# A change to a kernel

A Trainium2 kernel in Tile. Each change is traced through the code before it is run; then its result is given, and at the end why.

## The kernel

This version passes the check below. Parts that the changes do not touch are left out, as marked.

~~~python
# ... lines 1 to 3 stand in the diff
import concourse.tile as tile
from concourse import mybir
from concourse._compat import with_exitstack
from concourse.masks import make_identity
F32 = mybir.dt.float32
F32R = mybir.dt.float32r
AF = mybir.ActivationFunctionType
ALU = mybir.AluOpType
AX = mybir.AxisListType
PSUM = bass.MemoryType.PSUM
DRAM = bass.MemoryType.DRAM
P = 128
T = 512
GROUP = 8
HEADS = 8
D = 32
QUAD = 4
KG = HEADS * D // P
EPS = 1e-5
def group_norm_scales(nc, small, psum, tag, stats, gmat, eps_t):
    out = []
    for k in range(stats.shape[1]):
        mv = small.tile([P, 2], F32, name="gn_mv")
        nc.vector.bn_aggr(mv, stats[:, k, :, :].rearrange("p a s -> p (a s)"))
        ps = psum.tile([P, T], F32, name="gn_mean_ps", tag=tag)
        nc.tensor.matmul(ps[:, 0:1], lhsT=gmat, rhs=mv[:, 0:1], start=True, stop=True)
        sc = small.tile([P, 2], F32, name="gn_sc", bufs=4)
        nc.vector.tensor_copy(sc[:, 0:1], ps[:, 0:1])
        d = small.tile([P, 1], F32, name="gn_d")
        nc.vector.tensor_sub(d, mv[:, 0:1], sc[:, 0:1])
        e = small.tile([P, 1], F32, name="gn_e")
        nc.vector.scalar_tensor_tensor(e, d, d, mv[:, 1:2], ALU.mult, ALU.add)
        ps2 = psum.tile([P, T], F32, name="gn_var_ps", tag=tag)
        nc.tensor.matmul(ps2[:, 0:1], lhsT=gmat, rhs=e, start=True, stop=True)
        sd = small.tile([P, 1], F32, name="gn_sd")
        nc.scalar.activation(sd, ps2[:, 0:1], AF.Sqrt, bias=eps_t)
        nc.vector.reciprocal(sc[:, 1:2], sd)
        out.append(sc)
    return out
class Slots:
    def __init__(self):
        self.now = 0
        self.waiting = []
    def start(self, slot, gen):
        self.waiting.append([slot, gen])
    def run(self):
        for entry in list(self.waiting):
            if entry[0] <= self.now:
                try:
                    entry[0] = self.now + (next(entry[1]) or 1)
# ... lines 54 to 64 stand in the diff
    KD = DI // P
    R = w["W_dtT"].shape[0]
    NP = w["W_xpT"].shape[1]
    N = (NP - R) // 2
    HID = w["W1T"].shape[1]
# ... lines 70 to 91 stand in the diff
        return t
    def load_vec(name, src, k):
        t = wp.tile([P, k], F32, name=name)
        nc.sync.dma_start(t, src.rearrange("(k p) -> p k", p=P))
        return t
    gamma = load_vec("gamma", w["gamma"], KC)
    beta = load_vec("beta", w["beta"], KC)
    w_in = load_rows("w_in", w["W_inT"], KC)
    conv_w = wp.tile([P, KD, TAPS], F32, name="conv_w")
    nc.sync.dma_start(conv_w, w["conv_w"].rearrange("(k p) o t -> p k (o t)", p=P))
    conv_b = load_vec("conv_b", w["conv_b"], KD)
    w_xp = load_rows("w_xp", w["W_xpT"], KD)
    b_dt = load_vec("b_dt", w["b_dt"], KD)
# ... lines 105 to 111 stand in the diff
    b_1 = load_vec("b_1", w["b1"], KH)
    w_2 = load_rows("w_2", w["W2T"], KH)
    b_2 = load_vec("b_2", w["b2"], KC)
# ... lines 115 to 453 stand in the diff
        self.v = pool.tile([groups, P, L // P, P], F32, name="v_dram")
        self.x = pool.tile([groups, P, L], F32, name="x_dram")
    def image(self, b):
        return self.x[b * KG : (b + 1) * KG].rearrange("g c t -> (g c) t")
def load_stack(nc, dst, src, which):
    src = src.rearrange("s c h t -> s c (h t)")
    dst = dst.rearrange("p h t -> p (h t)").bitcast(F32)
    for i in range(2):
        if which:
            nc.sync.dma_start(dst[2 * i * D : 2 * (i + 1) * D, :], src.rearrange("s c x -> (s c) x"))
        else:
            for j in range(2):
                nc.sync.dma_start(dst[(2 * i + j) * D : (2 * i + j + 1) * D, :], src[i])
@with_exitstack
def attention_block(ctx, tc, b, stats, consts, w, out, scratch, range_t):
    nc = tc.nc
    ident, gmat, _, eps_t = consts
    C, L = out.shape
    KC = C // P
    NT = L // T
# ... lines 474 to 476 left out
    wp = ctx.enter_context(tc.tile_pool(name=f"l1w{b}", bufs=1))
    ps_s = ctx.enter_context(tc.tile_pool(name=f"l1pss{b}", bufs=2, space=PSUM))
    ps_a = ctx.enter_context(tc.tile_pool(name=f"l1psa{b}", bufs=1, space=PSUM))
    ps_2 = ctx.enter_context(tc.tile_pool(name=f"l1ps2{b}", bufs=1, space=PSUM))
    ps_o = ctx.enter_context(tc.tile_pool(name=f"l1pso{b}", bufs=1, space=PSUM))
# ... lines 482 to 486 left out
    p1 = ctx.enter_context(tc.tile_pool(name=f"l1p1{b}", bufs=1))
    p2 = ctx.enter_context(tc.tile_pool(name=f"l1p2{b}", bufs=2))
    kp = ctx.enter_context(tc.tile_pool(name=f"l1k{b}", bufs=NT + 1))
    ep = ctx.enter_context(tc.tile_pool(name=f"l1e{b}", bufs=6))
    keys = {}
# ... lines 492 to 503 left out
        with tc.tile_pool(name=f"l1p{b}", bufs=2) as pp:
# ... lines 505 to 528 left out
                halves = pp.tile([P, 2, KC, T], F32R, name="halves")
# ... lines 530 to 573 left out
    tiles = {}
# ... lines 575 to 601 left out
    def values(s):
        i, c = divmod(s, NC)
        g = i // NT
        if c == 0:
            tiles[i].po = ps_o.tile([P, T], F32, name="po")
        for h in range(4):
            nc.tensor.matmul(
                tiles[i].po[h * D : (h + 1) * D, :],
                lhsT=v[:, c, g * P + h * D : g * P + (h + 1) * D],
                rhs=todo[s].e[h // 2][:, h % 2, :],
                start=(c == 0),
                stop=(c == NC - 1),
            )
        del todo[s]
# ... lines 616 to 620 left out
            tile_.acc = ps_a.tile([P, 2, T], F32, name="acc")
# ... lines 622 to 625 left out
        acc, acc_p = tile_.acc, tile_.acc_p
# ... lines 627 to 642 left out
        acc = p1.tile([P, 3, T], F32, name="acc_sb")
        nc.vector.tensor_copy(acc[:, 0:2, :], d.acc)
        nc.vector.tensor_add(acc[:, 2, :], d.acc_2, d.acc_p[:, 0, :])
        po = p1.tile([P, T], F32, name="po_sb")
# ... lines 647 to 650 left out
        ps = ps_2.tile([P, T], F32, name="sums_ps", tag="a2")
# ... lines 652 to 657 left out
        nc.scalar.activation(res, res, AF.Identity, bias=b_qkv[:, 2 * KC + g : 2 * KC + g + 1])
        yield
        at = b * KG * NT + i
# ... lines 661 to 671 left out
    with tc.manual_schedule():
        logits(0)
        s = 0
        while s <= S or side.waiting:
# ... lines 676 to 698 left out
    ps = ctx.enter_context(tc.tile_pool(name="range_ps", bufs=1, space=PSUM))
# ... lines 700 to 714 left out
def attention_any_range(ctx, tc, consts, w, out, scratch):
    nc = tc.nc
    ident = consts[0]
    groups, _, L = scratch.x.shape
    B, C, _ = out.shape
    NT = L // T
# ... lines 721 to 723 left out
    p1 = ctx.enter_context(tc.tile_pool(name="g1", bufs=1))
    p2 = ctx.enter_context(tc.tile_pool(name="g2", bufs=2))
    ps = ctx.enter_context(tc.tile_pool(name="gps", bufs=2, space=PSUM))
# ... lines 727 to 731 left out
    with tc.For_i(0, groups, 1) as g:
# ... lines 733 to 737 left out
        bias = p1.tile([P, 1], F32, name="g_bias")
        nc.vector.tensor_copy(bias, bv.rearrange("p b g -> p (b g)")[:, bass.ds(g, 1)])
        with tc.For_i(0, NT, 1) as t:
# ... lines 741 to 745 left out
            for h in range(4):
# ... lines 747 to 764 left out
                po = ps.tile([2 * D, T], F32, name="g_po", bufs=1)
# ... lines 766 to 773 left out
                r = p2.tile([D, T], F32, name="g_r")
                nc.vector.reciprocal(r, po[D : 2 * D, :])
                nc.vector.tensor_mul(o[h * D : (h + 1) * D, :], po[0:D, :], r)
            nc.vector.scalar_tensor_tensor(o, o, bias, x, ALU.add, ALU.add)
            nc.sync.dma_start(out[bass.ds(g, 1), :, bass.ds(t * T, T)].rearrange("o c t -> (o c) t"), o)
@with_exitstack
def conv_preact_kernel(ctx: ExitStack, tc: tile.TileContext, x: bass.AP, w: dict, out: bass.AP):
    nc = tc.nc
    B, C, L = x.shape
    KC = C // P
    NT = L // T
    const = ctx.enter_context(tc.tile_pool(name="const", bufs=1))
    ident = const.tile([P, P], F32, name="ident")
    make_identity(nc, ident)
    gmat = const.tile([P, P], F32, name="gmat")
    nc.sync.dma_start(gmat, w["group_mean"])
    lnmat = const.tile([P, P], F32, name="lnmat")
    nc.vector.memset(lnmat, 1.0 / C)
    eps_t = const.tile([P, 1], F32, name="eps_t")
    nc.vector.memset(eps_t, EPS)
# ... lines 794 to 810 stand in the diff
def kernel(**inputs):
    import concourse.bacc as bacc
    import numpy as np
    from concourse.bass_utils import run_bass_kernel_spmd
    given = {n: np.asarray(a) for n, a in inputs.items()}
    B, C, H, W = given["x"].shape
    arrays = {"x": given["x"].reshape(B, C, H * W)}
    for name in ("gamma", "beta", "conv_w", "conv_b", "b_dt", "D", "b1", "b2"):
        arrays[name] = given[f"L0_conv_{name}"]
    for name in ("W_in", "W_xp", "W_dt", "W_out", "W1", "W2"):
        arrays[f"{name}T"] = given[f"L0_conv_{name}"].T
    arrays["qkv_wT"] = given["L1_conv_qkv_w"].T
    arrays["qkv_b"] = given["L1_conv_qkv_b"]
    qkv = np.arange(3 * C).reshape(3 * KG, 4, D)
    qkv[: 2 * KG] = qkv[: 2 * KG].transpose(0, 2, 1).reshape(2 * KG, 4, D)
    for name in ("qkv_wT", "qkv_b"):
        arrays[name] = arrays[name][..., qkv.reshape(-1)]
    arrays["group_mean"] = np.kron(np.eye(P // GROUP), np.ones((GROUP, GROUP))).astype(np.float32) / GROUP
    A_log = given["L0_conv_A_log"]
    R, (DI, N) = given["L0_conv_W_dt"].shape[1], A_log.shape
    arrays["A_log"] = A_log.reshape(-1, P // QUAD, QUAD, N // QUAD, QUAD).transpose(1, 4, 0, 2, 3).reshape(P, -1)
    arrays["sum4"] = np.kron(np.eye(P // QUAD), np.ones((QUAD, 1))).astype(np.float32)
    order = np.arange(P).reshape(P // QUAD, QUAD).T.reshape(-1)
# ... lines 834 to 837 left out
    pick = np.zeros((64 + R + 2 * N, N // QUAD, P // QUAD, QUAD), np.float32)
# ... lines 839 to 852 left out
~~~

## The check

Each version is built for the chip and then run in the instruction-level simulator with its race detector on. The run must end, and the outputs must be finite and agree with the reference within bounds. A version can fail by a data race, a semaphore race, a deadlock, NaN or inf, wrong values, a read of memory that it has not written, or a refusal by the build. The simulator fills memory that was never written with NaN and refuses most reads of bytes that still belong to an earlier tile. Tile gives a tile its slot at its first write; tiles of one tag take their slots in the order in which the code first writes them, while other ready work may be reordered; a deadlock over slots is found when the kernel is built.

## Change 1, to the kernel above

~~~diff
--- before.py
+++ after.py
@@ -1,3 +1,4 @@
+import heapq
 import math
 from contextlib import ExitStack
 import concourse.bass as bass
@@ -54,11 +55,148 @@
                 except StopIteration:
                     self.waiting.remove(entry)
         self.now += 1
+class Ring:
+    def __init__(self, pool, shape, name, bufs, dtype=F32, free=False):
+        self.make = lambda: pool.tile(shape, dtype, name=name, tag=name, bufs=bufs)
+        self.bufs, self.free = bufs, free
+        self.asked = 0
+        self.given = []
+class Buf:
+    def __init__(self, ring=None, parts=1, tile=None):
+        self.ring, self.parts, self.tile = ring, parts, tile
+        self.left, self.free, self.given = 0, 0.0, False
+    def __getitem__(self, part):
+        return (self, part)
+class Plan:
+    HANDOVER = 0.2
+    TABLE = 1.3
+    TABLES = {"exp": "natural_log_exp_and_others", "gelu": "gelu_and_others", "silu": "silu_and_others"}
+    class Task:
+        pass
+    def __init__(self, nc):
+        self.nc = nc
+        self.tasks = []
+        self.writer, self.readers = {}, {}
+    @staticmethod
+    def keys(items):
+        for item in items:
+            if isinstance(item, Buf):
+                for part in range(item.parts):
+                    yield item, part
+            else:
+                yield item
+    def add(self, engine, due, cost, emit, reads=(), writes=(), tables=(), lands=0.0):
+        task = Plan.Task()
+        task.engine, task.due, task.cost, task.emit = engine, due, cost, emit
+        task.tables, task.lands, task.at = tables, lands, len(self.tasks)
+        deps = set()
+        reads, writes = list(self.keys(reads)), list(self.keys(writes))
+        for key in reads:
+            deps.add(self.writer.get(key))
+        for key in writes:
+            deps.add(self.writer.get(key))
+            deps.update(self.readers.get(key, ()))
+        for key in reads:
+            self.readers.setdefault(key, []).append(task)
+        for key in writes:
+            self.writer[key], self.readers[key] = task, []
+        deps -= {None, task}
+        task.deps, task.behind = len(deps), []
+        task.ready, task.start = 0.0, None
+        for dep in deps:
+            dep.behind.append(task)
+        task.bufs = list({id(b): b for b, _ in reads + writes}.values())
+        for buf in task.bufs:
+            if buf.ring and not buf.left:
+                buf.turn = buf.ring.asked
+                buf.ring.asked += 1
+            buf.left += 1
+        self.tasks.append(task)
+    def room(self, task, now):
+        for buf in task.bufs:
+            ring = buf.ring
+            if not ring or buf.given:
+                continue
+            if not ring.free and len(ring.given) < buf.turn:
+                return False
+            if len(ring.given) >= ring.bufs:
+                old = ring.given[-ring.bufs]
+                if old.left or old.free > now:
+                    return False
+        return True
+    def order(self):
+        waiting = {}
+        for task in self.tasks:
+            waiting.setdefault(task.engine, [])
+            if not task.deps:
+                waiting[task.engine].append(task)
+        free = dict.fromkeys(waiting, 0.0)
+        times, now = [0.0], 0.0
+        table = None
+        out = []
+        dues = sorted(self.tasks, key=lambda task: task.due)
+        oldest = 0
+        while len(out) < len(self.tasks):
+            now = heapq.heappop(times)
+            while times and times[0] <= now:
+                heapq.heappop(times)
+            for engine, tasks in waiting.items():
+                if free[engine] > now:
+                    continue
+                while dues[oldest].start is not None and oldest + 1 < len(dues):
+                    oldest += 1
+                best = None
+                for task in tasks:
+                    if task.ready <= now and task.due <= dues[oldest].due + HORIZON:
+                        rank = (task.due + (SWITCH if task.tables and table not in task.tables else 0), task.at)
+                        if (best is None or rank < best[0]) and self.room(task, now):
+                            best = rank, task
+                if best is None:
+                    continue
+                task = best[1]
+                tasks.remove(task)
+                out.append(task)
+                task.table = None
+                end = now + task.cost
+                if task.tables and table not in task.tables:
+                    table = task.table = task.tables[0]
+                    end += self.TABLE
+                task.start = now
+                free[engine] = end
+                done = end + task.lands
+                heapq.heappush(times, end)
+                heapq.heappush(times, now)
+                task.new = [buf for buf in task.bufs if buf.ring and not buf.given]
+                for buf in task.new:
+                    buf.ring.given.append(buf)
+                    buf.given = True
+                for buf in task.bufs:
+                    buf.left -= 1
+                    buf.free = max(buf.free, done + self.HANDOVER)
+                    if not buf.left:
+                        heapq.heappush(times, buf.free)
+                for other in task.behind:
+                    other.deps -= 1
+                    other.ready = max(other.ready, done + (0 if other.engine == engine else self.HANDOVER))
+                    if not other.deps:
+                        waiting[other.engine].append(other)
+                        heapq.heappush(times, other.ready)
+        return out
+    def issue(self):
+        for task in self.order():
+            if task.table:
+                self.nc.scalar.preload_act_table_set(self.TABLES[task.table])
+            for buf in task.new:
+                buf.tile = buf.ring.make()
+            task.emit()
+SWITCH = 4
+HORIZON = 24
 @with_exitstack
-def mamba_block(ctx, tc, b, x, stats_in, stats_out, consts, w, out):
+def mamba_stage(ctx, tc, xs, stats_out, consts, w, outs):
     nc = tc.nc
     ident, gmat, lnmat, eps_t = consts
-    C, L = x.shape
+    IMAGES = len(xs)
+    C, L = xs[0].shape
     KC = C // P
     NT = L // T
     DI = w["conv_w"].shape[0]
@@ -70,22 +208,47 @@
     KH = HID // P
     TAPS = w["conv_w"].shape[2]
     HALO = TAPS - 1
-    PAIRS = KD // 2
     NQ = N // QUAD
+    PQ = P // QUAD
     LOW = 64
     NS = LOW + NP
-    wp = ctx.enter_context(tc.tile_pool(name=f"l0w{b}", bufs=1))
-    p1 = ctx.enter_context(tc.tile_pool(name=f"l0p1{b}", bufs=1))
-    p2 = ctx.enter_context(tc.tile_pool(name=f"l0p2{b}", bufs=2))
-    p3 = ctx.enter_context(tc.tile_pool(name=f"l0p3{b}", bufs=3))
-    rowp = ctx.enter_context(tc.tile_pool(name=f"l0r{b}", bufs=NQ))
-    drp = ctx.enter_context(tc.tile_pool(name=f"l0dr{b}", bufs=2, space=DRAM))
-    ps_y = ctx.enter_context(tc.tile_pool(name=f"l0psy{b}", bufs=1, space=PSUM))
-    ps_d = ctx.enter_context(tc.tile_pool(name=f"l0psd{b}", bufs=1, space=PSUM))
-    ps_a = ctx.enter_context(tc.tile_pool(name=f"l0psa{b}", bufs=2, space=PSUM))
-    ps_bn = ctx.enter_context(tc.tile_pool(name=f"l0psbn{b}", bufs=1, space=PSUM))
-    ps_f = ctx.enter_context(tc.tile_pool(name=f"l0psf{b}", bufs=2, space=PSUM))
-    ps_b = ctx.enter_context(tc.tile_pool(name=f"l0psb{b}", bufs=1, space=PSUM))
+    wp = ctx.enter_context(tc.tile_pool(name="l0w", bufs=1))
+    sb = ctx.enter_context(tc.tile_pool(name="l0s", bufs=2))
+    dr = ctx.enter_context(tc.tile_pool(name="l0d", bufs=2, space=DRAM))
+    ps = ctx.enter_context(tc.tile_pool(name="l0ps", bufs=2, space=PSUM))
+    def ring(name, bufs, n=1, pool=None, rows=P, dtype=F32, free=False):
+        return Ring(pool or sb, [rows, T] if n == 1 else [rows, n, T], name, bufs, dtype, free)
+    mm = ring("mm", 3, pool=ps, free=True)
+    r_yn, r_u, r_z = ring("yn", 3, KC), ring("u", KD + 1), ring("z", KD)
+    r_xm = Ring(sb, [P, HALO + T], "xm", 3)
+    r_tmp = ring("tmp", 3, free=True)
+    r_lw, r_dt = ring("lw", 2), ring("dt", 2)
+    r_dtr, r_dtur = ring("dt_rep", 4, 2), ring("dtu_rep", 4, 2)
+    r_b, r_c = ring("b", NQ), ring("c", NQ)
+    r_da0, r_da1 = ring("da0", 3), ring("da1", 2, pool=ps)
+    r_bn, r_dbu1 = ring("bn", 2, pool=ps), ring("dbu1", 3)
+    r_h, r_y = ring("h", 5, 2), ring("y", 1, pool=ps)
+    r_proj, r_bc = ring("proj", 2, rows=NS, dtype=F32R), ring("bc", 1, rows=NP)
+    r_hid, r_xb = ring("hid", 1, KH), ring("x_back", 1, KC)
+    r_gn = Ring(sb, [P, 8], "gn", 2)
+    plan = Plan(nc)
+    add = plan.add
+    def image_tile(x, t):
+        return x.rearrange("(k p) l -> p k l", p=P)[:, :, bass.ts(t, T)]
+    stats_in = [wp.tile([P, KC, NT, nc.vector.BN_STATS_DIM], F32, name=f"stats_in{b}") for b in range(IMAGES)]
+    stats_bufs = [Buf(parts=KC * NT, tile=s) for s in stats_in]
+    def first(b, t, due):
+        xt = Buf(r_h)
+        add("SP", due, 0.8, lambda: nc.sync.dma_start(xt.tile, image_tile(xs[b], t)), [], [xt], lands=3.0)
+        for k in range(KC):
+            add(
+                "DVE",
+                due,
+                0.7,
+                lambda k=k: nc.vector.bn_stats(stats_in[b][:, k, t, :], xt.tile[:, k, :]),
+                [xt],
+                [stats_bufs[b][k * NT + t]],
+            )
     def load_rows(name, src, k):
         t = wp.tile([P, k, src.shape[1]], F32, name=name)
         nc.sync.dma_start(t, src.rearrange("(k p) f -> p k f", p=P))
@@ -105,7 +268,7 @@
     d_vec = load_vec("d_vec", w["D"], KD)
     neg_a = wp.tile([P, KD, QUAD, NQ], F32, name="neg_a")
     nc.sync.dma_start(neg_a, w["A_log"].rearrange("p (k j q) -> p k j q", k=KD, j=QUAD))
-    sum4 = wp.tile([P, P // QUAD], F32, name="sum4")
+    sum4 = wp.tile([P, PQ], F32, name="sum4")
     nc.sync.dma_start(sum4, w["sum4"])
     w_out = load_rows("w_out", w["W_outT"], KD)
     w_1 = load_rows("w_1", w["W1T"], KC)
@@ -115,339 +278,328 @@
     nc.scalar.activation(neg_a, neg_a, AF.Exp)
     nc.vector.tensor_scalar_mul(neg_a, neg_a, -1.0)
     diag_d = wp.tile([P, KD, P], F32, name="diag_d")
-    perm = p1.tile([P, P], F32, name="perm", tag="bc")
+    perm = r_yn.make()[:, 0, 0:P]
     nc.sync.dma_start(perm, w["perm"])
     for k in range(KD):
         nc.vector.tensor_scalar_mul(diag_d[:, k, :], perm, d_vec[:, k : k + 1])
-    nc.vector.tensor_scalar_mul(conv_w, conv_w, 0.5)
-    nc.vector.tensor_scalar_mul(conv_b, conv_b, 0.5)
-    nc.vector.tensor_scalar_mul(w_out, w_out, 0.5)
+    taps = wp.tile([P, KD, TAPS, P], F32, name="taps")
+    for k in range(KD):
+        for j in range(TAPS):
+            nc.vector.tensor_scalar_mul(taps[:, k, j, :], ident, conv_w[:, k, j : j + 1])
     w_dt = wp.tile([NS, 2, DI], F32R, name="w_dt")
     nc.gpsimd.memset(w_dt.bitcast(F32), 0.0)
-    w_dt32 = p1.tile([R, DI], F32, name="w_dt32", tag="x_back")
+    pick = wp.tile([NS, NQ, P], F32R, name="pick")
+    w_dt32 = r_yn.make()[:R, 0, :]
     nc.sync.dma_start(w_dt32, w["W_dtT"])
     for row in (0, LOW):
         rows = slice(row, row + R)
         nc.vector.tensor_copy(w_dt[rows, 0, :], w_dt32)
         nc.vector.tensor_sub(w_dt[rows, 1, :], w_dt32, w_dt[rows, 0, :].bitcast(F32))
-    pick32 = p1.tile([NS, NQ, P], F32, name="pick32", tag="hid")
-    nc.sync.dma_start(pick32, w["pick"].rearrange("r (q p) -> r q p", p=P))
-    pick = wp.tile([NS, NQ, P], F32R, name="pick")
-    nc.vector.tensor_copy(pick, pick32)
-    state = wp.tile([P, KD, QUAD, NQ], F32, name="state")
+    pick32 = r_yn.make()[:NS, 0, :]
+    nc.sync.dma_start(pick32, w["pick"])
+    nc.vector.tensor_copy(pick.rearrange("r q p -> r (q p)"), pick32)
+    for _ in range(r_proj.bufs):
+        nc.gpsimd.memset(r_proj.make().bitcast(F32), 0.0)
+    state = wp.tile([P, IMAGES, KD, QUAD, NQ], F32, name="state")
     nc.vector.memset(state, 0.0)
-    halo = wp.tile([P, KD, HALO], F32, name="halo")
+    halo = wp.tile([P, IMAGES, KD, HALO], F32, name="halo")
     nc.vector.memset(halo, 0.0)
-    projs = []
-    for i in range(2):
-        t = wp.tile([NS, T], F32R, name=f"projs{i}")
-        nc.gpsimd.memset(t.bitcast(F32), 0.0)
-        projs.append(t)
-    gn = group_norm_scales(nc, p2, ps_f, "mm", stats_in, gmat, eps_t)
-    gn_bias = []
-    for k in range(KC):
-        t = wp.tile([P, 1], F32, name=f"gn_bias{k}")
-        nc.vector.scalar_tensor_tensor(t, gn[k][:, 0:1], -1.0, gn[k][:, 1:2], ALU.mult, ALU.mult)
-        gn_bias.append(t)
+    state_buf = Buf(parts=IMAGES * KD * QUAD * NQ, tile=state)
+    halo_buf = Buf(parts=IMAGES * KD, tile=halo)
+    scales = wp.tile([P, IMAGES, KC, 2], F32, name="scales")
+    scales_buf = Buf(parts=IMAGES * KC, tile=scales)
     def matmul(out, pairs):
         for i, (lhsT, rhs) in enumerate(pairs):
             nc.tensor.matmul(out, lhsT=lhsT, rhs=rhs, start=(i == 0), stop=(i == len(pairs) - 1))
-    def mm_tile(pool):
-        return pool.tile([P, T], F32, name="mm", tag="mm")
-    def image_tile(x, t):
-        return x.rearrange("(k p) l -> p k l", p=P)[:, :, bass.ts(t, T)]
+    def group_norm(b, k, due):
+        s = Buf(r_gn)
+        p1, p2 = Buf(mm), Buf(mm)
+        out = scales_buf[b * KC + k]
+        def aggregate():
+            nc.vector.bn_aggr(s.tile[:, 0:2], stats_in[b][:, k, :, :].rearrange("p a s -> p (a s)"))
+        def spread():
+            nc.vector.tensor_copy(s.tile[:, 2:3], p1.tile[:, 0:1])
+            nc.vector.tensor_sub(s.tile[:, 3:4], s.tile[:, 0:1], s.tile[:, 2:3])
+            nc.vector.scalar_tensor_tensor(
+                s.tile[:, 4:5], s.tile[:, 3:4], s.tile[:, 3:4], s.tile[:, 1:2], ALU.mult, ALU.add
+            )
+        def root():
+            nc.scalar.activation(s.tile[:, 5:6], p2.tile[:, 0:1], AF.Ln, bias=eps_t)
+            nc.scalar.activation(scales[:, b, k, 1:2], s.tile[:, 5:6], AF.Exp, scale=-0.5)
+        def shift():
+            nc.vector.scalar_tensor_tensor(
+                scales[:, b, k, 0:1], s.tile[:, 2:3], -1.0, scales[:, b, k, 1:2], ALU.mult, ALU.mult
+            )
+        add("DVE", due, 0.4, aggregate, [stats_bufs[b][k * NT + t] for t in range(NT)], [s])
+        add("PE", due, 0.4, lambda: matmul(p1.tile[:, 0:1], [(gmat, s.tile[:, 0:1])]), [s], [p1])
+        add("DVE", due, 0.6, spread, [p1], [s])
+        add("PE", due, 0.4, lambda: matmul(p2.tile[:, 0:1], [(gmat, s.tile[:, 4:5])]), [s], [p2])
+        add("ACT", due, 0.6, root, [p2], [s, out], ("exp",))
+        add("DVE", due, 0.2, shift, [s], [out])
     class Tile:
-        def __init__(self):
-            self.b, self.c, self.dt_rep, self.dtu_rep = [], [], {}, {}
+        pass
+    tiles = [Tile() for _ in range(IMAGES * NT)]
+    STEPS = KD * NQ * 2
+    def front(i):
+        b, t = divmod(i, NT)
+        d = tiles[i]
+        due = i * STEPS
+        yn = d.yn = Buf(r_yn, KC)
+        def norm(k):
+            y = yn.tile[:, k, :]
+            nc.scalar.activation(y, y, AF.Identity, bias=scales[:, b, k, 0:1], scale=scales[:, b, k, 1:2])
+        add("SP", due - 46, 0.8, lambda: nc.sync.dma_start(yn.tile, image_tile(xs[b], t)), [], [yn], lands=4.0)
+        for k in range(KC):
+            add("ACT", due - 41, 0.75, lambda k=k: norm(k), [yn[k], scales_buf[b * KC + k]], [yn[k]])
+        mean = Buf(mm)
+        add("PE", due - 40, 1.8, lambda: matmul(mean.tile, [(lnmat, yn.tile[:, k, :]) for k in range(KC)]), [yn], [mean])
+        sq = [Buf(r_tmp) for _ in range(KC)]
+        var = Buf(mm)
+        for k in range(KC):
+            def centre(k=k):
+                nc.vector.tensor_sub(yn.tile[:, k, :], yn.tile[:, k, :], mean.tile)
+            add("DVE", due - 39, 0.7, centre, [mean], [yn[k]])
+            square = lambda k=k: nc.scalar.activation(sq[k].tile, yn.tile[:, k, :], AF.Square)
+            add("ACT", due - 38, 0.65, square, [yn[k]], [sq[k], var] if k == 0 else [sq[k]])
+        def rstd():
+            nc.scalar.activation(var.tile, var.tile, AF.Ln, bias=eps_t)
+            nc.scalar.activation(var.tile, var.tile, AF.Exp, scale=-0.5)
+        add("PE", due - 37, 1.9, lambda: matmul(var.tile, [(lnmat, s.tile) for s in sq]), sq, [var])
+        add("ACT", due - 36, 1.25, rstd, [], [var], ("exp",))
+        for k in range(KC):
+            def scale(k=k):
+                y = yn.tile[:, k, :]
+                nc.vector.scalar_tensor_tensor(y, y, gamma[:, k : k + 1], var.tile, ALU.mult, ALU.mult)
+            def shift(k=k):
+                y = yn.tile[:, k, :]
+                nc.scalar.activation(y, y, AF.Identity, bias=beta[:, k : k + 1])
+            add("DVE", due - 35, 0.75, scale, [var], [yn[k]])
+            add("ACT", due - 34, 0.75, shift, [], [yn[k]])
+        d.u = [Buf(r_u) for _ in range(KD)]
+        for k in range(KD):
+            conv(d, b, k, due - 33 + 4 * k)
+        pp, bc = Buf(mm), Buf(r_bc)
+        proj = d.proj = Buf(r_proj)
+        d.bc = Buf(parts=1)
+        def project():
+            matmul(pp.tile[:NP, :], [(w_xp[:, k, :], d.u[k].tile) for k in range(KD)])
+        def halves():
+            nc.vector.tensor_sub(proj.tile[LOW:NS, :], pp.tile[:NP, :], proj.tile[:NP, :].bitcast(F32))
+        def store_bc():
+            d.bc.tile = dr.tile([2 * N, T], F32, name="bc_dram")
+            nc.sync.dma_start(d.bc.tile, bc.tile[R:NP, :])
+        add("PE", due - 14, 3.6, project, d.u, [pp, proj, bc])
+        add("ACT", due - 13, 0.6, lambda: nc.scalar.copy(proj.tile[:NP, :], pp.tile[:NP, :]), [pp], [proj])
+        add("ACT", due - 13, 0.6, lambda: nc.scalar.copy(bc.tile, pp.tile[:NP, :]), [pp], [bc])
+        add("SP", due - 12, 0.8, store_bc, [bc], [d.bc], lands=2.0)
+        add("DVE", due - 12, 0.7, halves, [pp, proj], [proj])
+        d.dt, d.dtu = [None] * KD, [None] * KD
+        for k in range(KD):
+            softplus(d, k, due - 12 + 3 * k + (4 if k else 0))
+    def conv(d, b, k, due):
+        px, pc, xm = Buf(mm), Buf(mm), Buf(r_xm, 2)
+        h = halo_buf[b * KD + k]
+        def project():
+            matmul(px.tile, [(w_in[:, c, bass.ts(k, P)], d.yn.tile[:, c, :]) for c in range(KC)])
+        def convolve():
+            matmul(pc.tile, [(taps[:, k, j, :], xm.tile[:, j : j + T]) for j in range(TAPS)])
+        def silu():
+            nc.scalar.activation(d.u[k].tile, pc.tile, AF.Silu, bias=conv_b[:, k : k + 1])
+        add("PE", due, 1.8, project, [d.yn], [px, xm])
+        add("POOL", due, 0.2, lambda: nc.gpsimd.tensor_copy(xm.tile[:, 0:HALO], halo[:, b, k, :]), [h], [xm[0]])
+        add("ACT", due + 1, 0.6, lambda: nc.scalar.copy(xm.tile[:, HALO:], px.tile), [px], [xm[1]])
+        add("POOL", due + 2, 0.2, lambda: nc.gpsimd.tensor_copy(halo[:, b, k, :], xm.tile[:, T:]), [xm], [h])
+        add("PE", due + 2, 3.6, convolve, [xm], [pc, d.u[k]])
+        add("ACT", due + 4, 0.6, silu, [pc], [d.u[k]], ("silu",))
+    def softplus(d, k, due):
+        pd, dt, lw, w1 = Buf(mm), Buf(r_dt), Buf(r_lw), Buf(r_tmp)
+        bias = b_dt[:, k : k + 1]
+        d.dt[k], d.dtu[k] = Buf(), Buf()
+        def exps():
+            nc.scalar.activation(dt.tile, pd.tile, AF.Relu, bias=bias)
+            nc.scalar.activation(pd.tile, pd.tile, AF.Abs, bias=bias)
+            nc.scalar.activation(pd.tile, pd.tile, AF.Exp, scale=-1.0)
+        def logs():
+            nc.scalar.activation(lw.tile, pd.tile, AF.Ln, bias=1.0)
+            nc.scalar.activation(w1.tile, pd.tile, AF.Identity, bias=1.0)
+        def rest():
+            nc.vector.scalar_tensor_tensor(w1.tile, w1.tile, -1.0, pd.tile, ALU.add, ALU.subtract)
+        def store(buf, src, name):
+            buf.tile = dr.tile([P, T], F32, name=name, bufs=2 * KD)
+            nc.sync.dma_start(buf.tile, src.tile)
+        add("PE", due, 0.8, lambda: matmul(pd.tile, [(w_dt[:, i, bass.ts(k, P)], d.proj.tile) for i in range(2)]), [d.proj], [pd, dt, lw])
+        add("ACT", due + 1, 1.95, exps, [], [pd, dt], ("exp",))
+        add("ACT", due + 1, 1.2, logs, [pd], [lw, w1], ("exp",))
+        add("DVE", due + 2, 0.7, rest, [pd], [w1])
+        add("POOL", due + 3, 1.27, lambda: nc.gpsimd.tensor_sub(lw.tile, lw.tile, w1.tile), [w1], [lw])
+        add("POOL", due + 3, 1.27, lambda: nc.gpsimd.tensor_add(dt.tile, dt.tile, lw.tile), [lw], [dt])
+        add("SP", due + 3.5, 0.8, lambda: store(d.dt[k], dt, "dt_dram"), [dt], [d.dt[k]], lands=2.0)
+        add("POOL", due + 3.5, 1.27, lambda: nc.gpsimd.tensor_mul(lw.tile, dt.tile, d.u[k].tile), [dt, d.u[k]], [lw])
+        add("SP", due + 4, 0.8, lambda: store(d.dtu[k], lw, "dtu_dram"), [lw], [d.dtu[k]], lands=2.0)
+    def gate(d, k, due):
+        pz, z = Buf(mm), Buf(r_z)
+        d.z.append(z)
+        def project():
+            matmul(pz.tile, [(w_in[:, c, bass.ds(DI + k * P, P)], d.yn.tile[:, c, :]) for c in range(KC)])
+        add("PE", due, 1.8, project, [d.yn], [pz, z])
+        add("ACT", due + 1, 0.6, lambda: nc.scalar.activation(z.tile, pz.tile, AF.Silu), [pz], [z], ("silu",))
+    def back(i):
+        b, t = divmod(i, NT)
+        d = tiles[i]
+        due = (i + 1) * STEPS + 3
+        yn = d.yn
+        for m in range(KC):
+            po = Buf(mm)
+            def project(k, po=po, m=m):
+                nc.tensor.matmul(
+                    po.tile, lhsT=w_out[:, k, bass.ts(m, P)], rhs=d.z[k].tile, start=(k == 0), stop=(k == KD - 1)
+                )
+            for k in range(0, KD, 2):
+                reads = d.z if k == 0 else d.z[k : k + 2]
+                add("PE", due + 2 * m, 1.9, lambda k=k, project=project: (project(k), project(k + 1)), reads, [po])
+            add(
+                "DVE",
+                due + 2 * m + 1,
+                0.7,
+                lambda m=m, po=po: nc.vector.tensor_add(yn.tile[:, m, :], yn.tile[:, m, :], po.tile),
+                [po],
+                [yn[m]],
+            )
+        hid = Buf(r_hid, KH)
+        xt = Buf(r_xb, KC)
+        add("SP", due + 6, 0.8, lambda: nc.sync.dma_start(xt.tile, image_tile(xs[b], t)), [], [xt], lands=4.0)
+        for f in range(KH):
+            ph = Buf(mm)
+            def up(f=f, ph=ph):
+                matmul(ph.tile, [(w_1[:, c, bass.ts(f, P)], yn.tile[:, c, :]) for c in range(KC)])
+            def gelu(f=f, ph=ph):
+                nc.scalar.activation(hid.tile[:, f, :], ph.tile, AF.Gelu, bias=b_1[:, f : f + 1])
+            add("PE", due + 5 + 1.5 * f, 1.9, up, [yn], [ph, hid] if f == 0 else [ph])
+            add("ACT", due + 6 + 1.5 * f, 0.7, gelu, [ph], [hid[f]], ("gelu",))
+        for m in range(KC):
+            acc = Buf(mm)
+            def down(f, acc=acc, m=m):
+                if f == 0:
+                    nc.tensor.matmul(acc.tile, lhsT=ident, rhs=yn.tile[:, m, :], start=True, stop=False)
+                for f in (f, f + 1):
+                    nc.tensor.matmul(
+                        acc.tile, lhsT=w_2[:, f, bass.ts(m, P)], rhs=hid.tile[:, f, :], start=False, stop=(f == KH - 1)
+                    )
+            for f in range(0, KH, 2):
+                reads = [hid, yn[m]] if f == 0 else [hid[f], hid[f + 1]]
+                add("PE", due + 19 + 4 * m + f / 2, 2.7 if f == 0 else 1.8, lambda f=f, down=down: down(f), reads, [acc])
+            def end(m=m, acc=acc):
+                x = xt.tile[:, m, :]
+                nc.vector.scalar_tensor_tensor(x, acc.tile, b_2[:, m : m + 1], x, ALU.add, ALU.add)
+                nc.vector.bn_stats(stats_out[b][:, m, t, :], x)
+            add("DVE", due + 24 + 4 * m, 1.45, end, [acc], [xt[m]])
+        add("SP", due + 29, 0.8, lambda: nc.sync.dma_start(image_tile(outs[b], t), xt.tile), [xt], [], lands=3.0)
     class Step:
-        def __init__(self):
-            self.da = [None, None]
-    tiles = [Tile() for _ in range(NT)]
-    LEAD_STEPS, LEAD = 4, 6
-    def front(t):
-        d = tiles[t]
-        yn = d.yn = p3.tile([P, KC, T], F32, name="yn")
-        nc.sync.dma_start(yn, image_tile(x, t))
-        yield 3
-        for k in range(KC):
-            nc.scalar.activation(
-                yn[:, k, :], yn[:, k, :], AF.Identity, bias=gn_bias[k], scale=gn[k][:, 1:2]
-            )
-        yield
-        mean = mm_tile(ps_f)
-        matmul(mean, [(lnmat, yn[:, k, :]) for k in range(KC)])
-        yield
-        for k in range(KC):
-            nc.vector.tensor_sub(yn[:, k, :], yn[:, k, :], mean)
-        yield
-        sq = [p3.tile([P, T], F32, name="sq", tag="th", bufs=4) for _ in range(KC)]
-        for k in range(KC):
-            nc.scalar.activation(sq[k], yn[:, k, :], AF.Square)
-        yield 3
-        var = mm_tile(ps_f)
-        matmul(var, [(lnmat, sq[k]) for k in range(KC)])
-        nc.scalar.preload_act_table_set("natural_log_exp_and_others")
-        nc.scalar.activation(var, var, AF.Ln, bias=eps_t)
-        nc.scalar.activation(var, var, AF.Exp, scale=-0.5)
-        yield
-        for k in range(KC):
-            nc.vector.scalar_tensor_tensor(
-                yn[:, k, :], yn[:, k, :], gamma[:, k : k + 1], var, ALU.mult, ALU.mult
-            )
-        yield
-        for k in range(KC):
-            nc.scalar.activation(yn[:, k, :], yn[:, k, :], AF.Identity, bias=beta[:, k : k + 1])
-        yield
-        u = d.u = [p3.tile([P, 2, T], F32, name="u") for _ in range(PAIRS)]
-        parts = Slots()
-        for k, at in enumerate((0, 2, 5, 7)):
-            parts.start(at, conv(d, k))
-        while parts.waiting:
-            parts.run()
-            yield
-        pp = mm_tile(ps_f)
-        for k in range(KD):
-            nc.tensor.matmul(
-                pp[:NP, :], lhsT=w_xp[:, k, :], rhs=u[k // 2][:, k % 2, :], start=(k == 0), stop=(k == KD - 1)
-            )
-            if k == 1:
-                yield
-        proj = d.proj = projs[t % 2]
-        nc.scalar.copy(proj[:NP, :], pp[:NP, :])
-        bc = p1.tile([NP, T], F32, name="bc")
-        nc.scalar.copy(bc, pp[:NP, :])
-        d.bc = drp.tile([2 * N, T], F32, name="bc_dram")
-        nc.sync.dma_start(d.bc, bc[R:NP, :])
-        yield
-        nc.vector.tensor_sub(proj[LOW:NS, :], pp[:NP, :], proj[:NP, :].bitcast(F32))
-        yield
-        d.dt, d.dtu = [], []
-        parts = Slots()
-        for k in range(KD):
-            parts.start(2 * k, softplus(d, k))
-        while parts.waiting:
-            parts.run()
-            yield
-    def conv(d, k):
-        px = mm_tile(ps_f)
-        matmul(px, [(w_in[:, c, bass.ts(k, P)], d.yn[:, c, :]) for c in range(KC)])
-        xm = p3.tile([P, HALO + T], F32, name="xm")
-        nc.gpsimd.tensor_copy(xm[:, 0:HALO], halo[:, k, :])
-        nc.scalar.copy(xm[:, HALO:], px)
-        nc.scalar.activation(px, px, AF.Identity, bias=conv_b[:, k : k + 1], scale=conv_w[:, k, HALO : HALO + 1])
-        yield
-        nc.gpsimd.tensor_copy(halo[:, k, :], xm[:, T:])
-        for j in range(HALO):
-            nc.vector.scalar_tensor_tensor(px, xm[:, j : j + T], conv_w[:, k, j : j + 1], px, ALU.mult, ALU.add)
-            if j == 0:
-                yield
-        yield
-        th = p3.tile([P, T], F32, name="th", tag="th", bufs=4)
-        nc.scalar.activation(th, px, AF.Tanh)
-        yield
-        nc.vector.scalar_tensor_tensor(d.u[k // 2][:, k % 2, :], th, 1.0, px, ALU.add, ALU.mult)
-    def softplus(d, k):
-        pd = mm_tile(ps_f)
-        matmul(pd, [(w_dt[:, i, bass.ts(k, P)], d.proj) for i in range(2)])
-        bias = b_dt[:, k : k + 1]
-        dt = p2.tile([P, T], F32, name="dt")
-        if k == 0:
-            nc.scalar.preload_act_table_set("natural_log_exp_and_others")
-        nc.scalar.activation(dt, pd, AF.Relu, bias=bias)
-        nc.scalar.activation(pd, pd, AF.Abs, bias=bias)
-        nc.scalar.activation(pd, pd, AF.Exp, scale=-1.0)
-        lw = p2.tile([P, T], F32, name="sp_l")
-        nc.scalar.activation(lw, pd, AF.Ln, bias=1.0)
-        w1 = p3.tile([P, T], F32, name="sp_w", tag="th", bufs=4)
-        nc.scalar.activation(w1, pd, AF.Identity, bias=1.0)
-        yield 2
-        nc.vector.scalar_tensor_tensor(w1, w1, -1.0, pd, ALU.add, ALU.subtract)
-        yield
-        nc.gpsimd.tensor_sub(lw, lw, w1)
-        nc.gpsimd.tensor_add(dt, dt, lw)
-        d.dt.append(drp.tile([P, T], F32, name="dt_dram", bufs=2 * KD))
-        nc.sync.dma_start(d.dt[k], dt)
-        dtu = p2.tile([P, T], F32, name="dtu")
-        nc.gpsimd.tensor_mul(dtu, dt, d.u[k // 2][:, k % 2, :])
-        d.dtu.append(drp.tile([P, T], F32, name="dtu_dram", bufs=2 * KD))
-        nc.sync.dma_start(d.dtu[k], dtu)
-    def gate(d, k):
-        d.z.append(p2.tile([P, T], F32, name="z", bufs=KD + 1))
-        pz = mm_tile(ps_b)
-        matmul(pz, [(w_in[:, c, bass.ds(DI + k * P, P)], d.yn[:, c, :]) for c in range(KC)])
-        th = p3.tile([P, T], F32, name="th_z", tag="th", bufs=4)
-        nc.scalar.activation(th, pz, AF.Tanh, scale=0.5)
-        yield
-        nc.vector.scalar_tensor_tensor(d.z[k], th, 1.0, pz, ALU.add, ALU.mult)
-    def back(t):
-        d = tiles[t]
-        yn, z = d.yn, d.z
-        for m in range(KC):
-            po = mm_tile(ps_b)
-            for k in range(KD):
-                nc.tensor.matmul(
-                    po,
-                    lhsT=w_out[:, k, bass.ts(m, P)],
-                    rhs=z[k],
-                    start=(k == 0),
-                    stop=(k == KD - 1),
-                )
-                if k % 2:
-                    yield
-            nc.vector.tensor_add(yn[:, m, :], yn[:, m, :], po)
-            yield
-        hid = p1.tile([P, KH, T], F32, name="hid")
-        xt = p1.tile([P, KC, T], F32, name="x_back")
-        nc.sync.dma_start(xt, image_tile(x, t))
-        for f in range(KH):
-            ph = mm_tile(ps_b)
-            matmul(ph, [(w_1[:, c, bass.ts(f, P)], yn[:, c, :]) for c in range(KC)])
-            nc.scalar.activation(hid[:, f, :], ph, AF.Gelu, bias=b_1[:, f : f + 1])
-            yield 3 if f == 1 else 1
-        nc.gpsimd.tensor_add(xt, xt, yn)
-        yield 5
-        for m in range(KC):
-            acc = mm_tile((ps_b, ps_f)[m])
-            for f in range(KH):
-                nc.tensor.matmul(
-                    acc, lhsT=w_2[:, f, bass.ts(m, P)], rhs=hid[:, f, :], start=(f == 0), stop=(f == KH - 1)
-                )
-                if f % 2:
-                    yield
-            slots.start(slots.now + 1, finish(t, xt, acc, m))
-    def finish(t, xt, acc, m):
-        nc.vector.scalar_tensor_tensor(xt[:, m, :], acc, b_2[:, m : m + 1], xt[:, m, :], ALU.add, ALU.add)
-        nc.vector.bn_stats(stats_out[:, m, t, :], xt[:, m, :])
-        if m == KC - 1:
-            nc.sync.dma_start(image_tile(out, t), xt)
-        yield
-    STEPS = KD * NQ * 2
-    LAG = 3
-    BUSY = (4, 10, 15, 21, 24, 26, 28, 30)
+        pass
     steps = {}
     def where(g):
-        t, r = divmod(g, STEPS)
+        i, r = divmod(g, STEPS)
         k, r = divmod(r, NQ * 2)
-        return t, k, r // 2, r % 2 * 2
+        return i, k, r // 2, r % 2 * 2
     def pooled(g):
-        return g % STEPS not in BUSY
-    def load_row(t, name, qd, at):
-        row = rowp.tile([P, T], F32, name=name)
-        src = tiles[t].bc[at + qd * QUAD : at + (qd + 1) * QUAD, :]
-        nc.sync.dma_start(row, src.partition_broadcast(P // QUAD))
+        return g % 4 != 3
+    def load_rep(g, name, src, ring_):
+        i, k, _, quarter = where(g)
+        rep = Buf(ring_, 2)
+        def load():
+            rows = src.tile.rearrange("(c j) t -> c (j t)", j=QUAD)[:, quarter * T : (quarter + 2) * T]
+            nc.sync.dma_start(rep.tile, rows.unsqueeze(1).to_broadcast([PQ, QUAD, 2 * T]))
+        add("SP", g - 7, 0.8, load, [src], [rep], lands=4.5)
+        return rep
+    def load_row(g, ring_, at):
+        i, _, qd, _ = where(g)
+        row = Buf(ring_)
+        def load():
+            src = tiles[i].bc.tile[at + qd * QUAD : at + (qd + 1) * QUAD, :]
+            nc.sync.dma_start(row.tile, src.partition_broadcast(PQ))
+        add("SP", g - 5, 0.8, load, [tiles[i].bc], [row], lands=4.0)
         return row
-    def load_rep(src, name, quarter, bufs):
-        rep = p2.tile([P, 2, T], F32, name=name, bufs=bufs)
-        rows = src.rearrange("(c j) t -> c (j t)", j=QUAD)[:, quarter * T : (quarter + 2) * T]
-        nc.sync.dma_start(rep, rows.unsqueeze(1).to_broadcast([P // QUAD, QUAD, 2 * T]))
-        return rep
-    def loads(s):
-        t, k, qd, quarter = where(s + 6)
-        if qd == 0 and t < NT:
-            d = tiles[t]
-            d.dtu_rep[k, quarter] = load_rep(d.dtu[k], "dtu_rep", quarter, 4)
-            d.dt_rep[k, quarter] = load_rep(d.dt[k], "dt_rep", quarter, 4)
-        for ahead, rows, at in ((6, "b", 0), (4, "c", N)):
-            t, k, qd, quarter = where(s + ahead)
-            if k == 0 and quarter == 0 and t < NT:
-                getattr(tiles[t], rows).append(load_row(t, rows, qd, at))
-    def broadcast_b(g):
-        t, k, qd, quarter = where(g)
+    def step(g):
+        i, k, qd, quarter = where(g)
+        b = i // NT
+        d = tiles[i]
+        s = steps[g] = Step()
+        if qd == 0:
+            d.dtu_rep[quarter] = load_rep(g, "dtu_rep", d.dtu[k], r_dtur)
+            d.dt_rep[quarter] = load_rep(g, "dt_rep", d.dt[k], r_dtr)
+        if k == 0 and quarter == 0:
+            d.b.append(load_row(g, r_b, 0))
+            d.c.append(load_row(g, r_c, N))
+        dt, dtu, rows_b, rows_c = d.dt_rep[quarter], d.dtu_rep[quarter], d.b[qd], d.c[qd]
+        states = [((b * KD + k) * QUAD + quarter + j) * NQ + qd for j in range(2)]
+        da = [Buf(r_da0), Buf(r_da1)]
+        bn, dbu1 = Buf(r_bn), Buf(r_dbu1)
+        h = s.h = Buf(r_h, 2)
+        def decay(j):
+            scale = neg_a[:, k, quarter + j, qd : qd + 1]
+            nc.scalar.activation(da[j].tile, dt.tile[:, j, :], AF.Exp, scale=scale)
+        def broadcast_b():
+            matmul(bn.tile, [(pick[:, qd, :], d.proj.tile)])
+        def times_b(engine, out, j, rows):
+            engine.tensor_mul(out.tile, dtu.tile[:, j, :], rows.tile)
+        def scan(j):
+            dbu = dbu1 if j else bn
+            initial = state[:, b, k, quarter + j, qd : qd + 1]
+            nc.vector.tensor_tensor_scan(h.tile[:, j, :], da[j].tile, dbu.tile, initial, ALU.mult, ALU.add)
+        def keep():
+            nc.scalar.copy(state[:, b, k, quarter : quarter + 2, qd : qd + 1], h.tile[:, :, T - 1 : T])
+        def times_c():
+            nc.gpsimd.tensor_tensor(h.tile, h.tile, rows_c.tile.unsqueeze(1).to_broadcast([P, 2, T]), ALU.mult)
+        for j in range(2):
+            add("ACT", g - 6 + j, 0.71, lambda j=j: decay(j), [dt[j]], [da[j]], ("exp",))
+        add("PE", g - 6, 0.4, broadcast_b, [d.proj], [bn])
+        if pooled(g):
+            add("POOL", g - 6, 1.27, lambda: times_b(nc.gpsimd, dbu1, 1, rows_b), [dtu[1], rows_b], [dbu1])
+        else:
+            add("DVE", g, 0.7, lambda: times_b(nc.vector, dbu1, 1, bn), [dtu[1], bn], [dbu1])
+        add("DVE", g, 0.7, lambda: times_b(nc.vector, bn, 0, bn), [dtu[0]], [bn])
+        for j, dbu in ((1, dbu1), (0, bn)):
+            add("DVE", g, 1.27, lambda j=j: scan(j), [da[j], dbu, state_buf[states[j]]], [h[j]])
+        add("ACT", g - 6, 0.25, keep, [h], [state_buf[at] for at in states])
+        add("POOL", g - 4, 2.36, times_c, [rows_c], [h])
         if quarter == 0:
-            bn = ps_bn.tile([P, T], F32, name="bn")
-            nc.tensor.matmul(bn, lhsT=pick[:, qd, :], rhs=tiles[t].proj, start=True, stop=True)
-            tiles[t].bn = bn
-    def decay(g, j):
-        t, k, qd, quarter = where(g)
-        da = (ps_a if j else p2).tile([P, T], F32, name=f"da{j}", **({} if j else {"bufs": 3}))
-        scale = neg_a[:, k, quarter + j, qd : qd + 1]
-        nc.scalar.activation(da, tiles[t].dt_rep[k, quarter][:, j, :], AF.Exp, scale=scale)
-        steps[g].da[j] = da
-    def times_b(g):
-        t, k, qd, quarter = where(g)
-        s = steps[g]
-        s.dbu1 = p3.tile([P, T], F32, name="dbu1")
-        if pooled(g):
-            nc.gpsimd.tensor_mul(s.dbu1, tiles[t].dtu_rep[k, quarter][:, 1, :], tiles[t].b[qd])
-    def scan(g):
-        t, k, qd, quarter = where(g)
-        s = steps[g]
-        d = tiles[t]
-        dtu = d.dtu_rep[k, quarter]
-        dbu0 = ps_d.tile([P, T], F32, name="dbu0")
-        if not pooled(g):
-            nc.vector.tensor_mul(s.dbu1, dtu[:, 1, :], d.bn)
-        nc.vector.tensor_mul(dbu0, dtu[:, 0, :], d.bn)
-        h = s.h = p3.tile([P, 2, T], F32, name="h", bufs=LAG + 2)
-        for j, dbu in ((1, s.dbu1), (0, dbu0)):
-            initial = state[:, k, quarter + j, qd : qd + 1]
-            nc.vector.tensor_tensor_scan(h[:, j, :], s.da[j], dbu, initial, ALU.mult, ALU.add)
-    def times_c(g):
-        t, k, qd, quarter = where(g)
-        h = steps[g].h
-        nc.gpsimd.tensor_copy(state[:, k, quarter : quarter + 2, qd : qd + 1], h[:, :, T - 1 : T])
-        nc.gpsimd.tensor_tensor(h, h, tiles[t].c[qd].unsqueeze(1).to_broadcast([P, 2, T]), ALU.mult)
-    def add_up(g):
-        t, k, qd, quarter = where(g)
-        d = tiles[t]
+            return
         if qd == 0:
-            d.y = ps_y.tile([P, T], F32, name="y")
-            nc.tensor.matmul(d.y, lhsT=diag_d[:, k, :], rhs=d.u[k // 2][:, k % 2, :], start=True, stop=False)
-        for j in range(QUAD):
-            nc.tensor.matmul(
-                d.y[j * (P // QUAD) : (j + 1) * (P // QUAD), :],
-                lhsT=sum4,
-                rhs=steps[g + j // 2].h[:, j % 2, :],
-                start=False,
-                stop=(qd == NQ - 1),
-            )
+            d.y = Buf(r_y)
+        y = d.y
+        pair = [steps.pop(g - 1), steps.pop(g)]
+        def add_up():
+            if qd == 0:
+                nc.tensor.matmul(y.tile, lhsT=diag_d[:, k, :], rhs=d.u[k].tile, start=True, stop=False)
+            for j in range(QUAD):
+                nc.tensor.matmul(
+                    y.tile[j * PQ : (j + 1) * PQ, :],
+                    lhsT=sum4,
+                    rhs=pair[j // 2].h.tile[:, j % 2, :],
+                    start=False,
+                    stop=(qd == NQ - 1),
+                )
+        add("PE", g - 3, 1.9 if qd == 0 else 1.1, add_up, [s.h for s in pair] + ([d.u[k]] if qd == 0 else []), [y])
         if qd == NQ - 1:
-            slots.start(slots.now, times_z(d, k))
-        del steps[g], steps[g + 1]
-    def times_z(d, k):
-        nc.vector.tensor_mul(d.z[k], d.y, d.z[k])
-        yield
-    slots = Slots()
+            add("DVE", g + 2.5, 0.7, lambda: nc.vector.tensor_mul(d.z[k].tile, y.tile, d.z[k].tile), [y], [d.z[k]])
+    for b in range(IMAGES):
+        for t in range(NT):
+            first(b, t, -60 + 10 * b)
+    for b in range(IMAGES):
+        for k in range(KC):
+            group_norm(b, k, -48 + 10 * b)
+    front(0)
+    for i, d in enumerate(tiles):
+        d.z, d.b, d.c, d.dt_rep, d.dtu_rep = [], [], [], {}, {}
+        if i + 1 < len(tiles):
+            front(i + 1)
+        for k in range(KD):
+            gate(d, k, i * STEPS + 8 * k - 1)
+            for g in range(NQ * 2):
+                step(i * STEPS + k * NQ * 2 + g)
+        back(i)
     with tc.manual_schedule():
-        for _ in front(0):
-            pass
-        G = NT * STEPS
-        def ahead(g):
-            loads(g)
-            if 0 <= g + 2 < G:
-                steps[g + 2] = Step()
-                decay(g + 2, 0)
-                times_b(g + 2)
-        for g in range(-6, 0):
-            ahead(g)
-            if 0 <= g + 2:
-                decay(g + 2, 1)
-        broadcast_b(0)
-        for t in range(NT):
-            d = tiles[t]
-            d.z = []
-            for k, at in enumerate((1, 11, 19, 22)):
-                slots.start(t * STEPS + at, gate(d, k))
-            slots.start((t + 1) * STEPS + 3, back(t))
-            if t + 1 < NT:
-                gen = front(t + 1)
-                if t == 0:
-                    for _ in range(LEAD_STEPS):
-                        next(gen)
-                slots.start(t * STEPS - (LEAD if t > 0 else 0), gen)
-        while slots.waiting or slots.now <= G + LAG:
-            g = slots.now
-            if g < G:
-                ahead(g)
-                scan(g)
-                times_c(g)
-            slots.run()
-            if g + 2 < G:
-                decay(g + 2, 1)
-            if g + 1 < G:
-                broadcast_b(g + 1)
-            if g % 2 and LAG <= g < G + LAG:
-                add_up(g - LAG)
+        plan.issue()
 class Scratch:
     def __init__(self, pool, groups, L):
         self.qk = pool.tile([groups, 2, L // T, 2, D, 4, T], F32, name="qk_dram")
@@ -794,17 +946,10 @@
     consts = (ident, gmat, lnmat, eps_t)
     scratch = Scratch(ctx.enter_context(tc.tile_pool(name="scratch", bufs=1, space=DRAM)), B * KG, L)
     range_t = const.tile([P, 2, B * KG * NT], F32, name="range_t")
+    stats1 = [const.tile([P, KC, NT, nc.vector.BN_STATS_DIM], F32, name=f"stats1{b}") for b in range(B)]
+    mamba_stage(tc, [x[b] for b in range(B)], stats1, consts, w, [scratch.image(b) for b in range(B)])
     for b in range(B):
-        stats0 = const.tile([P, KC, NT, nc.vector.BN_STATS_DIM], F32, name=f"stats0{b}")
-        stats1 = const.tile([P, KC, NT, nc.vector.BN_STATS_DIM], F32, name=f"stats1{b}")
-        with tc.tile_pool(name=f"first{b}", bufs=4) as pool:
-            for t in range(NT):
-                xt = pool.tile([P, KC, T], F32, name="x_first")
-                nc.sync.dma_start(xt, x[b].rearrange("(k p) l -> p k l", p=P)[:, :, bass.ts(t, T)])
-                for k in range(KC):
-                    nc.vector.bn_stats(stats0[:, k, t, :], xt[:, k, :])
-        mamba_block(tc, b, x[b], stats0, stats1, consts, w, scratch.image(b))
-        attention_block(tc, b, stats1, consts, w, out[b], scratch, range_t)
+        attention_block(tc, b, stats1[b], consts, w, out[b], scratch, range_t)
     flag = out_of_range(tc, range_t)
     with tc.If(flag > 0):
         attention_any_range(tc, consts, w, out, scratch)
~~~

### Trace

1. The hunks, in the order of the diff.
 - Imports: `heapq` is added.
 - New classes `Ring`, `Buf` and `Plan`: a list scheduler at build time. A `Ring` calls `pool.tile(..., tag=name, bufs=bufs)`, and a `Buf` gets its tile when its first task is issued.
 - Pools: the per-image pools become `l0w`, `l0s`, `l0d` and `l0ps`, with rings inside. The PSUM rings are mm 3, da1 2, bn 2 and y 1.
 - Weights: `taps` is added, the 0.5 factors go, and `perm`, `w_dt32` and `pick32` are staged in `yn` tiles.
 - `projs0/1` in `wp` become ring `proj` (bufs 2), and `state`, `halo` and `scales` gain an image index.
 - `group_norm`, `front`, `conv`, `softplus`, `gate`, `back` and `step` become tasks. Convolution moves to PE, and Tanh becomes `Silu`.
 - Caller: `stats0` and pool `first` go, and one `mamba_stage` serves all images.

2. Sizes. The old `enumerate((0, 2, 5, 7))` over k gives KD = 4, so DI = 512. The old `BUSY` runs to 30 inside `STEPS = KD * NQ * 2`, so STEPS = 32, NQ = 4 and N = 16. KC = 2 from the name's 256 channels. NP = R + 32. R is not printed. A rank of C/16 = 16 gives NP = 48 and NS = 64 + 48 = 112.

3. PSUM. A [P, 512] fp32 tile is one 2 KiB bank, and 3 + 2 + 2 + 1 = 8 banks. The Trainium skill's PSUM page gives 8 banks per partition. It fits exactly, and the attention pools open after `mamba_stage` has returned.

4. SBUF growth. Working tiles before, with HID = 1024: 170080 bytes (yn 12288, u 12288, th 8192, xm 6240, dbu1 6144, h 20480, dt, sp_l and dtu 12288, z 10240, both reps 32768, da0 6144, rows 16384, p1 22528, projs 4096). After: yn 12288, u 10240, z 8192, xm 6240, tmp 6144, lw and dt 8192, reps 32768, rows 16384, da0 and dbu1 12288, h 20480, proj 4096, bc 2048, hid 16384 and x_back 4096, which is 159840, plus `taps` 8192, or 168032. The total falls by about 2 KB while state grows by a few hundred bytes. No space refusal follows.

5. Staging shapes. `r_yn.make()[:, 0, 0:P]` is [128,128]. `[:R, 0, :]` is [R,512], which matches DI. `[:NS, 0, :]` is [NS,512], which matches NQ*P. Three makes use three slots. Tile 0's `yn` reuses the first, ordered behind the last reader of `perm`. Closed.

6. Planner order. Is a ring slot reused while its old tile has users still to be issued? `room` looks at `ring.given[-ring.bufs]` and refuses while `old.left`. `left` counts every task of the buffer, so for bn with 2 slots, step 2 waits until all tasks of step 0's bn are out. In issue order the old users come first, so a Tile wait points backwards. The out-of-order `free=True` rings use the same test. No cycle is seen. Whether `order()` runs `times` empty would need HID and the whole run; gates and `u` wait only on work of the previous tile, already listed.

7. Dependencies inside a step. At g = 0 `pooled(0)` is true: POOL writes dbu1 from dtu[1] and rows_b, and DVE writes bn in place. At g = 3 it is false: DVE reads bn for dbu1, then overwrites bn. The reader is recorded before the writer, and both are on DVE in that order. `keep` reads h and writes state, and `times_c` writes h afterwards, behind that reader. The scan of the next tile reads `state_buf[states[j]]`, behind `keep`. Tile adds the semaphores. Closed.

8. Operand legality. Scan j=1 takes da1 (PSUM) and dbu1 (SBUF); scan j=0 takes da0 (SBUF) and bn (PSUM). Each has one PSUM input, which the skill's PSUM page requires of VectorE. The POOL tasks touch dbu1, dtu, rows, h, c, lw, w1, dt, u, xm and halo, all SBUF. Closed.

9. Arithmetic. `taps[:, k, j, :]` is the identity times conv_w. Summing over four shifts of xm gives the old convolution, and Silu(x + conv_b) equals the old (tanh(x/2) + 1)·x/2. The gate used to be twice silu with w_out halved, and both factors are gone. `acc` begins with ident times yn, replacing `xt + yn`. In `down`, `for f in (f, f + 1)` evaluates the tuple first. The values agree.

10. The proj ring. Setup runs `for _ in range(r_proj.bufs): nc.gpsimd.memset(r_proj.make().bitcast(F32), 0.0)`. Those two tiles are made, zeroed and dropped; no `Buf` holds them. Later `proj = d.proj = Buf(r_proj)`, and `issue` runs `buf.tile = buf.ring.make()`, so tile 0 gets a third tile of the tag and tile 1 a fourth. Who writes proj under that name?
 - `nc.scalar.copy(proj.tile[:NP, :], pp.tile[:NP, :])` writes rows 0..47.
 - `nc.vector.tensor_sub(proj.tile[LOW:NS, :], ...)` writes rows 64..111.
 Nothing writes rows 48..63.

11. Who reads proj? `softplus` has `matmul(pd.tile, [(w_dt[:, i, bass.ts(k, P)], d.proj.tile) ...])` and `broadcast_b` has `matmul(bn.tile, [(pick[:, qd, :], d.proj.tile)])`. Both stream all 112 rows, 48..63 included. In the old code `projs[t % 2]` was the very tile that the memset wrote, so those rows were its own zeros. Now they are bytes last written through the dropped tiles.

12. Do zero weights close it? Rows R..63 of w_dt are zero, and physically the gap holds zero in both slots, so the arithmetic would come out right. The check is about ownership, however: the simulator refuses most reads of bytes that still belong to an earlier tile. The third tile takes the slot at its write of rows 0..47, and rows 48..63 still belong to the memset's tile. No printed line writes them again. The gap is absent only if NP = 64, that is R = 32; the old memset of the projs would then have had no purpose, as rows 0..63 and 64..127 would all have been written.

13. Remaining places. `xm` has its halo columns 0..2 written by POOL and the rest by ACT, complete before `convolve`. `bc` writes all NP rows and reads R..NP. `gn` reads only columns it has written. The DRAM tile `bc_dram` comes from a pool with `bufs=2`, outside the planner's rings; the store for tile i+2 needs four `u` slots freed by tile i+1, well after the row loads of tile i. Only the proj gap stays open.

14. Weighing. The build appears to go through: 8 banks, less SBUF than before, legal operands. The gap read is met at tile 0, at the first softplus or B-broadcast matmul, on every schedule. The forecast is a refused read of another tile's bytes. The remaining doubt is R, and whether the ownership record survives for rows that the new tile never wrote.

Verdict before the run: it reads memory that it has not written, or goes out of bounds (chance of passing: 24 in 100).

### Result

The version read memory that it had not written, or went out of bounds.

~~~text
RuntimeError: Attempt to read data for sbuf tensor proj_369 (id: 74) accessed memory that's potentially conflicting with
  - proj_158 (line 60, id: 37)
~~~

## Trying a fix

Steps 10 to 12 found it: proj_158 is a tile zeroed at setup and dropped, proj_369 a later one whose unwritten gap rows still belong to it. The repair must keep the zeroed tiles as the planner's own, spending no memset per image tile.

~~~diff
--- before.py
+++ after.py
@@ -299,6 +299,7 @@
     nc.sync.dma_start(pick32, w["pick"])
     nc.vector.tensor_copy(pick.rearrange("r q p -> r (q p)"), pick32)
-    for _ in range(r_proj.bufs):
-        nc.gpsimd.memset(r_proj.make().bitcast(F32), 0.0)
+    projs = [Buf(tile=r_proj.make()) for _ in range(r_proj.bufs)]
+    for p in projs:
+        nc.gpsimd.memset(p.tile.bitcast(F32), 0.0)
     state = wp.tile([P, IMAGES, KD, QUAD, NQ], F32, name="state")
     nc.vector.memset(state, 0.0)
@@ -380,5 +381,5 @@
             conv(d, b, k, due - 33 + 4 * k)
         pp, bc = Buf(mm), Buf(r_bc)
-        proj = d.proj = Buf(r_proj)
+        proj = d.proj = projs[i % len(projs)]
         d.bc = Buf(parts=1)
         def project():
~~~

Every matmul on proj now reads a tile whose gap rows its own memset wrote. Space is unchanged: two tiles of tag proj. Reuse is ordered by `writer` and `readers`: front(i + 2) is added after all steps of tile i, so `project` waits for their `broadcast_b` readers. A Buf without a ring passes `room`. The planned order may shift slightly; the main risk is a later fault that this read hid. Chance of passing: 83 in 100.

The patched version passed the check.

The pass confirms the fault and that the check finds no second one behind it; the patched version was not run on a chip. The patch makes the gap rows part of the tile that is read: both zeroed tiles stay in use, and the planner's own records order their reuse. It gives up only the fresh tile for each use; two remain. By the code the matmuls read the same zeros in the gap as before the patch, so the patch quiets the check and does not change the values that they read. "The repair must keep the zeroed tiles" is too strong: zeroing each new tile before its first copy would also supply the rows.

## Why change 1 failed

The deciding rule, that most reads of bytes that still belong to an earlier tile are refused, comes from the check. Before the change `projs[t % 2]` protected these lines, since the tile read was the tile zeroed.

By the code only the checker objects: both slots of the tag were zeroed, nothing later writes the gap, and `w_dt` is zero there. A chip would likely read the same zeros (not run).

The trace in hindsight. Steps 10 to 12 decided it. The result settles step 14's doubt: the ownership record survives for rows that the new tile never wrote, and NP is below 64. It also shows that the build went through.

Step 13 is false in "needs four `u` slots freed by tile i+1". With `KD + 1` = 5 slots, the four `u` buffers of tile i+2 displace one of tile i and three of tile i+1. Its conclusion about `bc_dram` stands, and the patched version passed with those lines unchanged. Step 6 is false in the same way where it says that `u` waits only on work of the previous tile: the first `u` of tile i+1 takes the slot of the last `u` of tile i-1.

R = 16 in step 2, HID = 1024 in step 4 and the four taps in steps 4, 9 and 13 were guesses, as no printed line gives them. The finding needs only R below 32.

To carry over. When zeroed fixed tiles become ring tiles made afresh for each use, check that every byte an instruction reads is written through the new tile itself; zeros left in the slot by a dropped tile of the same tag do not count for the checker.
